# Two cross-attention layers over eight batches as one hand-synchronised five-engine pipeline, with projections, score maxima and output projections interleaved as numbered work items

A Trainium2 kernel in raw Bass, reviewed for correctness before it was run.

## The reference

~~~python
import numpy as np
import jax
import jax.numpy as jnp
def _softmax(x, axis=-1):
    return jax.nn.softmax(x, axis=axis)
def _gelu(x):
    return jax.nn.gelu(x, approximate=True)
def _silu(x):
    return jax.nn.silu(x)
def _sigmoid(x):
    return jax.nn.sigmoid(x)
def _layernorm(x, axis=-1, eps=1e-05):
    m = jnp.mean(x, axis=axis, keepdims=True)
    v = jnp.var(x, axis=axis, keepdims=True)
    return (x - m) / jnp.sqrt(v + eps)
def _scatter_add(tgt, idx, src, axis=0):
    return tgt.at[idx].add(src)
def _segment_sum(src, seg, n):
    return jax.ops.segment_sum(src, seg, n)
kernel_name = 'mk_xattn_seq_d2_seqx_r4_41b850'
def setup_inputs(seed: int=0):
    np.random.seed(seed)
    _w = jnp.asarray
    def _rec_inputs():
        import jax
        import jax.numpy as jnp
        _rk = jax.random.key(seed)
        x = -0.0002928 + 1 * jax.random.normal(jax.random.fold_in(_rk, 1), (8, 512, 256), jnp.float32)
        _lenS = 512 - jax.random.randint(jax.random.fold_in(_rk, 7), (8,), 0, max(1, 512 // 4) + 1, jnp.int32)
        _lenS2 = 1024 - jax.random.randint(jax.random.fold_in(_rk, 8), (8,), 0, max(1, 1024 // 4) + 1, jnp.int32)
        _ctx_1024P = jax.random.normal(jax.random.fold_in(_rk, 11), (8, 16, 256), jnp.float32)
        _ctx_1024c = jax.random.dirichlet(jax.random.fold_in(_rk, 511), 0.3 * jnp.ones((16,), jnp.float32), (8, 1024))
        _ctx_1024t = jnp.einsum('bsk,bkd->bsd', _ctx_1024c, _ctx_1024P)
        _ctx_1024t = _ctx_1024t * jax.lax.rsqrt(jnp.mean(jnp.square(_ctx_1024t)) + 1e-12) * 0.953939
        ctx_1024 = -1.39393e-06 + 0.999914 * (_ctx_1024t + 0.3 * jax.random.normal(jax.random.fold_in(_rk, 611), (8, 1024, 256), jnp.float32))
        return (x, ctx_1024)
    x, ctx_1024 = _rec_inputs()
    def _L0_xattn_setup():
        import jax, jax.numpy as jnp
        import numpy as np
        D_MODEL = 256
        N_HEADS = 16
        D_K = D_MODEL // N_HEADS
        LN_EPS = 1e-05
        def _attention(query, key_value, W_qkv, b_qkv, W_o, b_o, ln_gamma, ln_beta):
            B, Sq, _ = query.shape
            Skv = key_value.shape[1]
            Wq, Wk, Wv = (W_qkv[:D_MODEL], W_qkv[D_MODEL:2 * D_MODEL], W_qkv[2 * D_MODEL:])
            bq, bk, bv = (b_qkv[:D_MODEL], b_qkv[D_MODEL:2 * D_MODEL], b_qkv[2 * D_MODEL:])
            Q = (query @ Wq.T + bq).reshape(B, Sq, N_HEADS, D_K).transpose(0, 2, 1, 3)
            K = (key_value @ Wk.T + bk).reshape(B, Skv, N_HEADS, D_K).transpose(0, 2, 1, 3)
            V = (key_value @ Wv.T + bv).reshape(B, Skv, N_HEADS, D_K).transpose(0, 2, 1, 3)
            scores = jnp.einsum('bhqd,bhkd->bhqk', Q.astype(jnp.float32), K.astype(jnp.float32))
            scores = scores / np.sqrt(D_K)
            attn = jax.nn.softmax(scores, axis=-1)
            context = jnp.einsum('bhqk,bhkd->bhqd', attn, V.astype(jnp.float32)).astype(query.dtype)
            context = context.transpose(0, 2, 1, 3).reshape(B, Sq, D_MODEL)
            output = context @ W_o.T + b_o
            x = output + query
            mu = jnp.mean(x, axis=-1, keepdims=True)
            var = jnp.mean(jnp.square(x - mu), axis=-1, keepdims=True)
            return (x - mu) / jnp.sqrt(var + LN_EPS) * ln_gamma + ln_beta
        key = jax.random.key(seed)
        ks = jax.random.split(key, 8)
        B, Sq, Skv = (2, 512, 512)
        scale = 1.0 / np.sqrt(D_MODEL)
        return {'query': jax.random.normal(ks[0], (B, Sq, D_MODEL), dtype=jnp.float32), 'key_value': jax.random.normal(ks[1], (B, Skv, D_MODEL), dtype=jnp.float32), 'W_qkv': jax.random.normal(ks[2], (3 * D_MODEL, D_MODEL), dtype=jnp.float32) * scale, 'b_qkv': jax.random.normal(ks[3], (3 * D_MODEL,), dtype=jnp.float32) * 0.01, 'W_o': jax.random.normal(ks[4], (D_MODEL, D_MODEL), dtype=jnp.float32) * scale, 'b_o': jax.random.normal(ks[5], (D_MODEL,), dtype=jnp.float32) * 0.01, 'ln_gamma': jnp.ones((D_MODEL,), dtype=jnp.float32), 'ln_beta': jnp.zeros((D_MODEL,), dtype=jnp.float32)}
    _L0_xattn_all = _L0_xattn_setup()
    _L0_xattn_in = {k: v for k, v in _L0_xattn_all.items() if k in ('W_qkv', 'b_qkv', 'W_o', 'b_o', 'ln_gamma', 'ln_beta')}
    del _L0_xattn_all
    def _L1_xattn_setup():
        import jax, jax.numpy as jnp
        import numpy as np
        D_MODEL = 256
        NUM_HEADS = 16
        HEAD_DIM = D_MODEL // NUM_HEADS
        SCALE = HEAD_DIM ** (-0.5)
        LN_EPS = 1e-05
        Q_EPS = 1e-05
        def bit_quant(W):
            gamma = jnp.mean(jnp.abs(W))
            Wq = jnp.clip(jnp.round(W / (gamma + Q_EPS)), -1.0, 1.0) * gamma
            return W + jax.lax.stop_gradient(Wq - W)
        def layer_norm(x, gamma, beta):
            mu = jnp.mean(x, axis=-1, keepdims=True)
            var = jnp.mean(jnp.square(x - mu), axis=-1, keepdims=True)
            return (x - mu) * jax.lax.rsqrt(var + LN_EPS) * gamma + beta
        key = jax.random.key(seed)
        ks = jax.random.split(key, 8)
        B, T, T_ctx, C = (4, 256, 512, D_MODEL)
        w_std = C ** (-0.5)
        return {'x': jax.random.normal(ks[0], (B, T, C), jnp.float32), 'context': jax.random.normal(ks[1], (B, T_ctx, C), jnp.float32), 'Wq': jax.random.normal(ks[2], (C, C), jnp.float32) * w_std, 'bq': jnp.zeros((C,), jnp.float32), 'Wk': jax.random.normal(ks[3], (C, C), jnp.float32) * w_std, 'bk': jnp.zeros((C,), jnp.float32), 'Wv': jax.random.normal(ks[4], (C, C), jnp.float32) * w_std, 'bv': jnp.zeros((C,), jnp.float32), 'Wo': jax.random.normal(ks[5], (C, C), jnp.float32) * w_std, 'bo': jnp.zeros((C,), jnp.float32), 'ln_gamma': jnp.ones((C,), jnp.float32), 'ln_beta': jnp.zeros((C,), jnp.float32)}
    _L1_xattn_all = _L1_xattn_setup()
    _L1_xattn_in = {k: v for k, v in _L1_xattn_all.items() if k in ('Wq', 'bq', 'Wk', 'bk', 'Wv', 'bv', 'Wo', 'bo', 'ln_gamma', 'ln_beta')}
    del _L1_xattn_all
    return {'x': x, 'ctx_1024': ctx_1024, 'L0_xattn_W_qkv': _L0_xattn_in['W_qkv'], 'L0_xattn_b_qkv': _L0_xattn_in['b_qkv'], 'L0_xattn_W_o': _L0_xattn_in['W_o'], 'L0_xattn_b_o': _L0_xattn_in['b_o'], 'L0_xattn_ln_gamma': _L0_xattn_in['ln_gamma'], 'L0_xattn_ln_beta': _L0_xattn_in['ln_beta'], 'L1_xattn_Wq': _L1_xattn_in['Wq'], 'L1_xattn_bq': _L1_xattn_in['bq'], 'L1_xattn_Wk': _L1_xattn_in['Wk'], 'L1_xattn_bk': _L1_xattn_in['bk'], 'L1_xattn_Wv': _L1_xattn_in['Wv'], 'L1_xattn_bv': _L1_xattn_in['bv'], 'L1_xattn_Wo': _L1_xattn_in['Wo'], 'L1_xattn_bo': _L1_xattn_in['bo'], 'L1_xattn_ln_gamma': _L1_xattn_in['ln_gamma'], 'L1_xattn_ln_beta': _L1_xattn_in['ln_beta']}
def reference(x, ctx_1024, L0_xattn_W_qkv, L0_xattn_b_qkv, L0_xattn_W_o, L0_xattn_b_o, L0_xattn_ln_gamma, L0_xattn_ln_beta, L1_xattn_Wq, L1_xattn_bq, L1_xattn_Wk, L1_xattn_bk, L1_xattn_Wv, L1_xattn_bv, L1_xattn_Wo, L1_xattn_bo, L1_xattn_ln_gamma, L1_xattn_ln_beta):
    import jax
    import jax.numpy as jnp
    def _L0_xattn_ref(query, key_value, W_qkv, b_qkv, W_o, b_o, ln_gamma, ln_beta):
        import jax, jax.numpy as jnp
        import numpy as np
        D_MODEL = 256
        N_HEADS = 16
        D_K = D_MODEL // N_HEADS
        LN_EPS = 1e-05
        def _attention(query, key_value, W_qkv, b_qkv, W_o, b_o, ln_gamma, ln_beta):
            B, Sq, _ = query.shape
            Skv = key_value.shape[1]
            Wq, Wk, Wv = (W_qkv[:D_MODEL], W_qkv[D_MODEL:2 * D_MODEL], W_qkv[2 * D_MODEL:])
            bq, bk, bv = (b_qkv[:D_MODEL], b_qkv[D_MODEL:2 * D_MODEL], b_qkv[2 * D_MODEL:])
            Q = (query @ Wq.T + bq).reshape(B, Sq, N_HEADS, D_K).transpose(0, 2, 1, 3)
            K = (key_value @ Wk.T + bk).reshape(B, Skv, N_HEADS, D_K).transpose(0, 2, 1, 3)
            V = (key_value @ Wv.T + bv).reshape(B, Skv, N_HEADS, D_K).transpose(0, 2, 1, 3)
            scores = jnp.einsum('bhqd,bhkd->bhqk', Q.astype(jnp.float32), K.astype(jnp.float32))
            scores = scores / np.sqrt(D_K)
            attn = jax.nn.softmax(scores, axis=-1)
            context = jnp.einsum('bhqk,bhkd->bhqd', attn, V.astype(jnp.float32)).astype(query.dtype)
            context = context.transpose(0, 2, 1, 3).reshape(B, Sq, D_MODEL)
            output = context @ W_o.T + b_o
            x = output + query
            mu = jnp.mean(x, axis=-1, keepdims=True)
            var = jnp.mean(jnp.square(x - mu), axis=-1, keepdims=True)
            return (x - mu) / jnp.sqrt(var + LN_EPS) * ln_gamma + ln_beta
        return _attention(query, key_value, W_qkv, b_qkv, W_o, b_o, ln_gamma, ln_beta)
    def _L1_xattn_ref(x, context, Wq, bq, Wk, bk, Wv, bv, Wo, bo, ln_gamma, ln_beta):
        import jax, jax.numpy as jnp
        import numpy as np
        D_MODEL = 256
        NUM_HEADS = 16
        HEAD_DIM = D_MODEL // NUM_HEADS
        SCALE = HEAD_DIM ** (-0.5)
        LN_EPS = 1e-05
        Q_EPS = 1e-05
        def bit_quant(W):
            gamma = jnp.mean(jnp.abs(W))
            Wq = jnp.clip(jnp.round(W / (gamma + Q_EPS)), -1.0, 1.0) * gamma
            return W + jax.lax.stop_gradient(Wq - W)
        def layer_norm(x, gamma, beta):
            mu = jnp.mean(x, axis=-1, keepdims=True)
            var = jnp.mean(jnp.square(x - mu), axis=-1, keepdims=True)
            return (x - mu) * jax.lax.rsqrt(var + LN_EPS) * gamma + beta
        B, T, C = x.shape
        T_ctx = context.shape[1]
        residual = x
        xn = layer_norm(x, ln_gamma, ln_beta)
        q = xn @ bit_quant(Wq).T + bq
        k = context @ bit_quant(Wk).T + bk
        v = context @ bit_quant(Wv).T + bv
        q = q.reshape(B, T, NUM_HEADS, HEAD_DIM)
        k = k.reshape(B, T_ctx, NUM_HEADS, HEAD_DIM)
        v = v.reshape(B, T_ctx, NUM_HEADS, HEAD_DIM)
        scores = jnp.einsum('bqhd,bkhd->bhqk', q, k) * SCALE
        probs = jax.nn.softmax(scores, axis=-1)
        out = jnp.einsum('bhqk,bkhd->bqhd', probs, v).reshape(B, T, C)
        return residual + (out @ bit_quant(Wo).T + bo)
    x = _L0_xattn_ref(x, ctx_1024, L0_xattn_W_qkv, L0_xattn_b_qkv, L0_xattn_W_o, L0_xattn_b_o, L0_xattn_ln_gamma, L0_xattn_ln_beta)
    x = _L1_xattn_ref(x, ctx_1024, L1_xattn_Wq, L1_xattn_bq, L1_xattn_Wk, L1_xattn_bk, L1_xattn_Wv, L1_xattn_bv, L1_xattn_Wo, L1_xattn_bo, L1_xattn_ln_gamma, L1_xattn_ln_beta)
    return x
_drawn_inputs = setup_inputs
def setup_inputs(seed=0):
    import zlib
    import numpy as np
    out = dict(_drawn_inputs(seed))
    spreads = {'L0_xattn_ln_gamma': (1.0, 0.2),
     'L0_xattn_ln_beta': (0.0, 0.1),
     'L1_xattn_bq': (0.0, 0.8),
     'L1_xattn_bk': (0.0, 0.8),
     'L1_xattn_bv': (0.0, 0.1),
     'L1_xattn_bo': (0.0, 0.1),
     'L1_xattn_ln_gamma': (1.0, 0.6),
     'L1_xattn_ln_beta': (0.0, 0.8)}
    factors = {'L0_xattn_b_qkv': 6.668, 'L0_xattn_b_o': 6.335}
    for name, (base, spread) in spreads.items():
        noise = np.random.default_rng([zlib.crc32(name.encode()), seed]).standard_normal(out[name].shape)
        drawn = base * np.exp(spread * noise) if base else spread * noise
        out[name] = jnp.asarray(drawn.astype(out[name].dtype))
    for name, factor in factors.items():
        out[name] = (out[name] * factor).astype(out[name].dtype)
    return out
~~~

## The kernel

A first version; none has passed the check yet.

The kernel runs both cross-attention layers as sixteen units, one per layer and batch. While the score, exp and value matmuls of a unit run, it prepares the next unit's K, Q and V and the next group's row maxima and finishes the previous unit's output projection, residual and layer norm. Near-fp32 scores come from six bf16 partial products stacked on 96 contraction rows, plus two rows that carry the negated row maximum. The projections, score maxima and output projections are numbered work items that alternate between two PSUM banks, so the `work_full` and `work_done` counts follow from the item number, also inside the hardware loops. Layer 1 weights are ternary-quantised on the chip during the first unit.

~~~python
from contextlib import ExitStack
import concourse.bass as bass
from concourse import mybir
ALU = mybir.AluOpType
ACT = mybir.ActivationFunctionType
AX = mybir.AxisListType
F32 = mybir.dt.float32
BF16 = mybir.dt.bfloat16
P = 128
B, SQ, SK, D, H = 8, 512, 1024, 256, 16
DH = D // H
GH = 4
NG = H // GH
QB = SQ // P
KB = SK // P
NC = D // P
BANK = 512
KH = SK // BANK
K_PART = (0, 1, 2, 0, 1, 0)
Q_PART = (0, 0, 0, 1, 1, 2)
NT = len(K_PART)
ROWS = NT * DH
SROWS = ROWS + 2
LN_EPS = 1e-5
QUANT_EPS = 1e-5
SCALE = float(DH) ** -0.5
HALF_TILES = KH + 1
TILES = NC * HALF_TILES
NEXT_MAX = (6, 6, 5, 5, 5, 5, 0, 0)
Q, K, V, O = range(4)
def prep_items(layer):
    rows = [("xnT", c) for c in range(NC)] if layer == 1 else []
    return (rows + [("k", 0, 0), ("k", 0, 1), ("q", 0), ("v", 0)],
            [("v", 1), ("v", 2), ("v", 3)],
            [("k", 1, 0), ("k", 1, 1), ("q", 1)],
            [])
def max_items(g):
    return [("max", g, h, qb, kh) for h in range(GH) for qb in range(QB) for kh in range(KH)]
class Unit:
    def __init__(self, index, layer, batch, w0, parity, before, after):
        self.index, self.layer, self.batch = index, layer, batch
        self.w0, self.parity, self.before, self.after = w0, parity, before, after
        self.plan = {}
        for g in range(NG):
            todo = max_items((g + 1) % NG) if g + 1 < NG or after is not None else []
            late = [("maxT", (g + 1) % NG)] if todo else []
            if after is not None:
                late += prep_items(after)[g]
            if g == NG - 1 and before is not None:
                late += [("o", 0), ("o", 1)]
            for kb, n in enumerate(NEXT_MAX):
                self.plan[g, kb], todo = todo[:n], todo[n:]
            half = (len(late) + 1) // 2
            self.plan[g, KB - 2] += late[:half]
            self.plan[g, KB - 1] += late[half:]
        self.order = [item for at in sorted(self.plan) for item in self.plan[at]]
        self.number = {item: n for n, item in enumerate(self.order)}
    def work(self, item):
        return self.w0 + self.number[item]
    def slot(self, item):
        return (self.parity + self.number[item]) % 2
class Prologue(Unit):
    def __init__(self):
        self.index, self.layer, self.batch, self.w0, self.parity = -1, 0, -1, 0, 0
        self.before, self.after = None, 0
        self.order = [i for group in prep_items(0) for i in group] + max_items(0) + [("maxT", 0)]
        self.number = {item: n for n, item in enumerate(self.order)}
def plan_units():
    prologue = Prologue()
    w = len(prologue.order)
    entries = []
    for layer in range(2):
        for batch in (0, 1, B - 1):
            before = None if layer == 0 and batch == 0 else (0 if batch == 0 else layer)
            after = (1 if layer == 0 else None) if batch == B - 1 else layer
            n = len(Unit(0, layer, batch, 0, 0, before, after).order)
            entries.append((layer, batch, w, n, before, after))
            w += n * (B - 2 if batch == 1 else 1)
            assert batch != 1 or n % 2 == 0
    return prologue, entries
def xattn_two_layers(nc, a, out):
    x_in = {0: a["x"], 1: nc.dram_tensor("layer0_out", (B, SQ, D), F32, kind="Internal").ap()}
    x_out = {0: x_in[1], 1: out}
    prologue, entries = plan_units()
    def run_units(eng, body):
        for layer, batch, w, n, before, after in entries:
            if batch == 1:
                with eng.Fori(1, B - 1) as i:
                    body(Unit(i + layer * B if layer else i, layer, i, (i - 1) * n + w, w % 2, before, after))
            else:
                body(Unit(layer * B + batch, layer, batch, w, w % 2, before, after))
    def wait(eng, sem, count):
        if not isinstance(count, int) or count > 0:
            eng.wait_ge(sem, count)
    def settle(eng):
        eng.wait_ge(const_in, N_CONST * 16)
    with ExitStack() as ctx:
        def sb(name, shape, dt=F32):
            return ctx.enter_context(nc.sbuf_tensor(name, shape, dt))
        def sem(name):
            return ctx.enter_context(nc.semaphore(name))
        k6 = sb("k6", [P, H, SK], BF16)
        q6 = sb("q6", [P, H, SQ], BF16)
        vx = sb("vx", [P, NG, KB, GH, 2 * DH])
        probs = sb("probs", [P, 2, GH, SQ])
        ctx_t = sb("ctx_t", [P, NC, SK])
        x_t = sb("x_t", [P, NC, SQ])
        full = sb("full", [P, 2, BANK])
        rest = sb("rest", [P, BANK])
        ks = sb("ks", [P, NC, 3, SK], BF16)
        qs = sb("qs", [P, NC, 3, SQ], BF16)
        vs = sb("vs", [P, KB, D])
        rows = sb("rows", [P, QB, D])
        rows_n = sb("rows_n", [P, QB, D])
        o_raw = sb("o_raw", [P, 2, SQ])
        num = sb("num", [P, SQ])
        den = sb("den", [P, SQ])
        rden = sb("rden", [P, SQ])
        attn_t = sb("attn_t", [P, NC, SQ])
        res = sb("res", [P, QB, D])
        resb = sb("resb", [P, QB, D])
        y = sb("y", [P, QB, D])
        fin = sb("fin", [P, QB, D])
        negmax = sb("negmax", [P, KH, GH * QB])
        nm = sb("nm", [P, GH * QB])
        nm_parts = sb("nm_parts", [P, 2, GH * QB], BF16)
        nm_t = sb("nm_t", [2 * GH * QB, P], BF16)
        stats = sb("stats", [P, 2, QB, 6])
        mv = sb("mv", [P, 2, QB, 2])
        var = sb("var", [P, 2, QB])
        rstd = sb("rstd", [P, 2, QB])
        wts = sb("wts", [P, 2, 4, NC, D])
        absum = sb("absum", [P, 4])
        gam = sb("gam", [P, 4])
        thr = sb("thr", [P, 2, 4])
        tern = sb("tern", [P, 2, NC, D])
        ones = sb("ones", [P, P])
        eye = sb("eye", [P, P])
        eyeb = sb("eyeb", [P, P], BF16)
        mhalf = sb("mhalf", [P, QB])
        bqk = sb("bqk", [P, 2, 2, NC])
        bv = sb("bv", [P, 2, D])
        bo = sb("bo", [P, 2, D])
        ln0 = sb("ln0", [P, 2, D])
        ln1 = sb("ln1", [P, 2, NC])
        ps = ctx.enter_context(nc.psum_tensor("ps", [P, 2, 2 * BANK], F32))
        pw = ctx.enter_context(nc.psum_tensor("pw", [P, 2, BANK], F32))
        po = ctx.enter_context(nc.psum_tensor("po", [P, 2, BANK], F32))
        const_in = sem("const_in")
        wts_in = [sem(f"wts_in{l}") for l in range(2)]
        ctx_in = sem("ctx_in")
        x_t_in = sem("x_t_in")
        rows_in = sem("rows_in")
        res_in = sem("res_in")
        restacked = [sem(f"restacked{g}") for g in range(NG)]
        max_placed = sem("max_placed")
        o_moved = [sem(f"o_moved{p}") for p in range(2)]
        stored = sem("stored")
        consts_set = sem("consts_set")
        ones_set = sem("ones_set")
        abs_summed = sem("abs_summed")
        total_ready = sem("total_ready")
        quant_link = sem("quant_link")
        work_full = sem("work_full")
        work_done = sem("work_done")
        scores_full = sem("scores_full")
        probs_ready = sem("probs_ready")
        pv_done = sem("pv_done")
        o_copied = sem("o_copied")
        high_done = sem("high_done")
        split_link = sem("split_link")
        split_done = sem("split_done")
        v_placed = sem("v_placed")
        max_link = sem("max_link")
        max_split = sem("max_split")
        attn_link = sem("attn_link")
        attn_ready = sem("attn_ready")
        resb_ready = sem("resb_ready")
        stat_link = sem("stat_link")
        var_ready = sem("var_ready")
        norm_link = sem("norm_link")
        fin_ready = sem("fin_ready")
        rstat_link = sem("rstat_link")
        rvar_ready = sem("rvar_ready")
        rnorm_link = sem("rnorm_link")
        rows_ready = sem("rows_ready")
        block = ctx.enter_context(nc.Block())
        N_CONST = 9
        W_LAST = entries[-1][2] + entries[-1][3]
        W_END = W_LAST + 2
        def rows_of(dram, batch):
            return dram[batch].rearrange("(t p) d -> p t d", p=P)
        @block.sync
        def _(sp):
            def load_inputs(layer, batch):
                sp.dma_start(ctx_t[:], a["ctxT"][batch].rearrange("(c p) n -> p c n", p=P)).then_inc(ctx_in, 16)
                if layer == 0:
                    sp.dma_start(x_t[:], a["xT"][batch].rearrange("(c p) n -> p c n", p=P)).then_inc(x_t_in, 16)
            def restack(index, g):
                half, lane = g // 2, 64 * (g % 2)
                sp.wait_ge(split_done, index * TILES + (half + 1) * HALF_TILES)
                for t in range(NT):
                    sp.dma_start(k6[DH * t:DH * t + DH, GH * g:GH * g + GH, :],
                                 ks[lane:lane + 64, half, K_PART[t], :]).then_inc(restacked[g], 16)
                    sp.dma_start(q6[DH * t:DH * t + DH, GH * g:GH * g + GH, :],
                                 qs[lane:lane + 64, half, Q_PART[t], :]).then_inc(restacked[g], 16)
            def place_max(u, g):
                sp.wait_ge(work_done, u.work(("maxT", g)) + 1)
                sp.dma_start(q6[ROWS:SROWS, GH * g:GH * g + GH, :], nm_t[:, :]).then_inc(max_placed, 16)
            def move_o(index, g):
                sp.wait_ge(o_copied, index * NG + g + 1)
                wait(sp, attn_ready, index * NC + g // 2)
                lane = 64 * (g % 2)
                for c, t in ((0, num), (1, den)):
                    sp.dma_start(t[lane:lane + 64, :], o_raw[c:P:2, g % 2, :]).then_inc(o_moved[g % 2], 16)
            def load_residual(index, layer, batch):
                wait(sp, resb_ready, index)
                if layer == 1:
                    sp.wait_ge(stored, batch * 16 + 16)
                settle(sp)
                sp.dma_start(res[:], rows_of(x_in[layer], batch)).then_inc(res_in, 16)
            load_inputs(0, 0)
            sp.dma_start(bqk[:].rearrange("p l k c -> p (l k c)"), a["bqk"]).then_inc(const_in, 16)
            sp.dma_start(eye[:], a["eye"]).then_inc(const_in, 16)
            for l in range(2):
                sp.dma_start(bv[:, l, :], a["bv"][l:l + 1, :].to_broadcast([P, D])).then_inc(const_in, 16)
                sp.dma_start(bo[:, l, :], a["bo"][l:l + 1, :].to_broadcast([P, D])).then_inc(const_in, 16)
                sp.dma_start(ln0[:, l, :], a["ln0"][l:l + 1, :].to_broadcast([P, D])).then_inc(const_in, 16)
            sp.dma_start(ln1[:].rearrange("p k c -> p (k c)"), a["ln1"]).then_inc(const_in, 16)
            for g in range(NG):
                restack(0, g)
            place_max(prologue, 0)
            def unit(u):
                U = u.index
                if u.after is not None:
                    sp.wait_ge(work_done, u.w0)
                    settle(sp)
                    next_batch = 0 if u.after != u.layer else u.batch + 1
                    load_inputs(u.after, next_batch)
                    if u.after == 1:
                        if u.layer == 1:
                            sp.wait_ge(rows_ready, U - (B - 1))
                        sp.wait_ge(stored, next_batch * 16 + 16)
                        settle(sp)
                        sp.dma_start(rows[:], rows_of(x_in[1], next_batch)).then_inc(rows_in, 16)
                if u.before is not None:
                    last_batch = B - 1 if u.before != u.layer else u.batch - 1
                    move_o(U - 1, NG - 1)
                    sp.wait_ge(scores_full, U * (NG * KB * 2))
                    restack(U, NG - 1)
                    load_residual(U - 1, u.before, last_batch)
                for g in range(NG):
                    if g > 0:
                        move_o(U, g - 1)
                        if u.after is not None:
                            sp.wait_ge(scores_full, U * (NG * KB * 2) + g * KB * 2)
                            restack(U + 1, g - 1)
                    if g + 1 < NG or u.after is not None:
                        place_max(u, (g + 1) % NG)
                if u.before is not None:
                    if u.before == 0:
                        sp.wait_ge(fin_ready, U)
                    else:
                        sp.wait_ge(work_done, u.work(("o", 1)) + 1)
                    settle(sp)
                    sp.dma_start(rows_of(x_out[u.before], last_batch), fin[:]).then_inc(stored, 16)
            run_units(sp, unit)
            move_o(2 * B - 1, NG - 1)
            load_residual(2 * B - 1, 1, B - 1)
            sp.wait_ge(work_done, W_END)
            sp.dma_start(rows_of(out, B - 1), fin[:]).then_inc(stored, 16)
            sp.wait_ge(stored, 2 * B * 16)
        @block.tensor
        def _(pe):
            def start_work(u, item):
                wait(pe, work_done, u.work(item) - 1)
                return pw[:, u.slot(item), :]
            def o_proj(dst, layer, o):
                for j in range(2):
                    qb = 2 * o + j
                    for c in range(NC):
                        mm = nc.tensor.matmul(dst[:, D * j:D * j + D], attn_t[:, c, P * qb:P * qb + P],
                                              wts[:, layer, O, c, :], start=(c == 0), stop=(c == NC - 1))
                return mm
            def work(u, item):
                dst = start_work(u, item)
                kind, nl, U = item[0], u.after, u.index
                if kind == "max":
                    _, g, h, qb, kh = item
                    if (h, qb, kh) == (0, 0, 0):
                        pe.wait_ge(restacked[g], (U + (g == 0)) * (2 * NT * 16) + 2 * NT * 16)
                    s = GH * g + h
                    mm = nc.tensor.matmul(dst, q6[0:ROWS, s, P * qb:P * qb + P],
                                          k6[0:ROWS, s, BANK * kh:BANK * kh + BANK], start=True, stop=True)
                elif kind == "maxT":
                    pe.wait_ge(max_split, U * NG + (item[1] or NG) + 1)
                    mm = nc.tensor.transpose(dst.bitcast(BF16)[0:2 * GH * QB, 0:P],
                                             nm_parts[:].rearrange("p k n -> p (k n)"), eyeb[:])
                elif kind == "xnT":
                    pe.wait_ge(rows_ready, U - (B - 1) + 1)
                    for qb in range(QB):
                        mm = nc.tensor.transpose(dst[:, P * qb:P * qb + P],
                                                 rows_n[:, qb, P * item[1]:P * item[1] + P], eye[:])
                elif kind == "k":
                    _, half, kh = item
                    if (half, kh) == (0, 0):
                        pe.wait_ge(ctx_in, U * 16 + 32)
                    for c in range(NC):
                        mm = nc.tensor.matmul(dst, wts[:, nl, K, c, P * half:P * half + P],
                                              ctx_t[:, c, BANK * kh:BANK * kh + BANK],
                                              start=(c == 0), stop=(c == NC - 1))
                elif kind == "q":
                    half = item[1]
                    if half == 0:
                        if nl == 0:
                            pe.wait_ge(x_t_in, U * 16 + 32)
                        else:
                            pe.wait_ge(work_done, u.work(("xnT", NC - 1)) + 1)
                    for c in range(NC):
                        mm = nc.tensor.matmul(dst, wts[:, nl, Q, c, P * half:P * half + P], x_t[:, c, :],
                                              start=(c == 0), stop=(c == NC - 1))
                elif kind == "v":
                    for j in range(2):
                        kb = 2 * item[1] + j
                        for c in range(NC):
                            mm = nc.tensor.matmul(dst[:, D * j:D * j + D], ctx_t[:, c, P * kb:P * kb + P],
                                                  wts[:, nl, V, c, :], start=(c == 0), stop=(c == NC - 1))
                else:
                    if item[1] == 0:
                        pe.wait_ge(attn_ready, U * NC)
                    mm = o_proj(dst, u.before, item[1])
                mm.then_inc(work_full, 1)
            def scores(u, g, kb, p):
                step = u.index * (NG * KB) + (g * KB + kb)
                if kb == 0 and p == 0:
                    pe.wait_ge(max_placed, (u.index * NG + g + 1) * 16)
                wait(pe, probs_ready, step * 2 + (p - 1))
                for j in range(2):
                    s = GH * g + 2 * p + j
                    mm = nc.tensor.matmul(ps[:, p, BANK * j:BANK * j + BANK],
                                          k6[0:SROWS, s, P * kb:P * kb + P], q6[0:SROWS, s, :],
                                          start=True, stop=True)
                mm.then_inc(scores_full, 1)
            def values(index, g, kb):
                if kb == 0:
                    pe.wait_ge(v_placed, index * NG + g + 1)
                    wait(pe, o_copied, index * NG + (g - 1))
                pe.wait_ge(probs_ready, index * (NG * KB * 2) + (g * KB + kb + 1) * 2)
                for h in range(GH):
                    mm = nc.tensor.matmul(po[32 * h:32 * h + 32, g % 2, :], vx[:, g, kb, h, :],
                                          probs[:, kb % 2, h, :], start=(kb == 0), stop=(kb == KB - 1))
                mm.then_inc(pv_done, 1)
            pe.wait_ge(const_in, N_CONST * 16)
            pe.wait_ge(wts_in[0], 4 * 16)
            pe.wait_ge(consts_set, 1)
            for item in prologue.order:
                work(prologue, item)
            pe.wait_ge(abs_summed, 4)
            nc.tensor.matmul(po[:, 1, 0:4], ones[:], absum[:], start=True, stop=True).then_inc(total_ready, 1)
            def unit(u):
                for g in range(NG):
                    for kb in range(KB):
                        items = u.plan[g, kb]
                        third = (len(items) + 2) // 3
                        scores(u, g, kb, 0)
                        for item in items[:third]:
                            work(u, item)
                        scores(u, g, kb, 1)
                        for item in items[third:2 * third]:
                            work(u, item)
                        if kb > 0:
                            values(u.index, g, kb - 1)
                        elif g > 0:
                            values(u.index, g - 1, KB - 1)
                        elif u.before is not None:
                            values(u.index - 1, NG - 1, KB - 1)
                        for item in items[2 * third:]:
                            work(u, item)
            run_units(pe, unit)
            values(2 * B - 1, NG - 1, KB - 1)
            pe.wait_ge(attn_ready, 2 * B * NC)
            for o in range(2):
                pe.wait_ge(work_done, W_LAST + o - 1)
                o_proj(pw[:, (W_LAST + o) % 2, :], 1, o).then_inc(work_full, 1)
        @block.scalar
        def _(act):
            for l in range(2):
                for m in range(4):
                    act.dma_start(wts[:, l, m, :, :], a["wts"][l, m].rearrange("(c p) n -> p c n", p=P)
                                  ).then_inc(wts_in[l], 16)
            def copy_o(index, g):
                act.wait_ge(pv_done, index * (NG * KB) + (g + 1) * KB)
                wait(act, o_moved[g % 2], (index * NC + g // 2) * 32)
                nc.scalar.copy(o_raw[:, g % 2, :], po[:, g % 2, :]).then_inc(o_copied, 1)
            def unit(u):
                for g in range(NG):
                    for kb in range(KB):
                        step = u.index * (NG * KB) + (g * KB + kb)
                        wait(act, pv_done, step - 1)
                        for p in range(2):
                            act.wait_ge(scores_full, step * 2 + (p + 1))
                            nc.scalar.activation(probs[:, kb % 2, 2 * p:2 * p + 2, :].rearrange("p h n -> p (h n)"),
                                                 ps[:, p, :], ACT.Exp, scale=SCALE).then_inc(probs_ready, 1)
                        if kb == 0 and g > 0:
                            copy_o(u.index, g - 1)
                        elif kb == 0 and u.before is not None:
                            copy_o(u.index - 1, NG - 1)
            run_units(act, unit)
            copy_o(2 * B - 1, NG - 1)
        @block.vector
        def _(dve):
            nc.vector.memset(ones[:], 1.0)
            nc.vector.memset(mhalf[:], -0.5)
            nc.vector.memset(k6[ROWS:SROWS, :, :], 1.0)
            nc.vector.memset(vx[:, :, :, :, 1:2 * DH:2], 1.0)
            dve.wait_ge(const_in, N_CONST * 16)
            nc.vector.tensor_copy(eyeb[:], eye[:]).then_inc(consts_set, 1)
            def work(u, item):
                src = pw[:, u.slot(item), :]
                kind, nl, U, n = item[0], u.after, u.index, u.work(item)
                dve.wait_ge(work_full, n + 1)
                if kind == "max":
                    _, g, h, qb, kh = item
                    nc.vector.tensor_reduce(negmax[:, kh, QB * h + qb:QB * h + qb + 1], src, AX.X, ALU.max,
                                            negate=True).then_inc(work_done, 1)
                    if (h, qb, kh) == (GH - 1, QB - 1, KH - 1):
                        split_max(u, g, n + 1)
                elif kind == "maxT":
                    wait(dve, max_placed, (U * NG + (item[1] or NG)) * 16)
                    nc.vector.tensor_copy(nm_t[:], src.bitcast(BF16)[0:2 * GH * QB, 0:P]).then_inc(work_done, 1)
                elif kind == "xnT":
                    c = item[1]
                    nc.vector.tensor_scalar(x_t[:, c, :], src, ln1[:, 0, c:c + 1], ln1[:, 1, c:c + 1],
                                            ALU.mult, ALU.add).then_inc(work_done, 1)
                elif kind in "kq":
                    half, kh = item[1], item[2] if kind == "k" else KH
                    parts = ks[:, half, :, BANK * kh:BANK * kh + BANK] if kind == "k" else qs[:, half, :, :]
                    at = half * HALF_TILES + kh
                    wait(dve, split_done, (U + 1) * TILES + (at - 1))
                    b = K if kind == "k" else Q
                    nc.vector.tensor_scalar(full[:, at % 2, :], src, bqk[:, nl, b, half:half + 1], None,
                                            ALU.add).then_inc(work_done, 1)
                    dve.wait_ge(work_done, n + 1)
                    nc.vector.tensor_copy(parts[:, 0, :], full[:, at % 2, :]).then_inc(high_done, 1)
                elif kind == "v":
                    if item[1] == 0:
                        wait(dve, v_placed, (U + 1) * NG)
                    nc.vector.tensor_tensor(vs[:, 2 * item[1]:2 * item[1] + 2, :],
                                            src.rearrange("p (j n) -> p j n", j=2),
                                            bv[:, nl:nl + 1, :].to_broadcast([P, 2, D]),
                                            ALU.add).then_inc(work_done, 1)
                else:
                    empty_o(src, u.before, U, item[1])
                    if item[1] == 1 and u.before == 0:
                        variance(y, 0, u.work(item) + 1, stat_link, (U - 1) * 5, var_ready)
            def empty_o(src, layer, index, o):
                if o == 0:
                    dve.wait_ge(resb_ready, index)
                    if layer == 0:
                        wait(dve, fin_ready, index - 1)
                    else:
                        dve.wait_ge(stored, (index - 1) * 16)
                dst = y if layer == 0 else fin
                nc.vector.tensor_tensor(dst[:, 2 * o:2 * o + 2, :], src.rearrange("p (j n) -> p j n", j=2),
                                        resb[:, 2 * o:2 * o + 2, :], ALU.add).then_inc(work_done, 1)
            def variance(t, s, n, link, at, ready):
                if n is not None:
                    dve.wait_ge(work_done, n)
                for qb in range(QB):
                    nc.vector.bn_stats(stats[:, s, qb, :], t[:, qb, :]).then_inc(link, 1)
                dve.wait_ge(link, at + QB)
                settle(dve)
                for qb in range(QB):
                    last = nc.vector.bn_aggr(mv[:, s, qb, :], stats[:, s, qb, :])
                last.then_inc(link, 1)
                dve.wait_ge(link, at + QB + 1)
                nc.vector.tensor_scalar(var[:, s, :], mv[:, s, :, 1], LN_EPS, None, ALU.add).then_inc(ready, 1)
            def split_max(u, g, n):
                count = u.index * NG + (g or NG)
                dve.wait_ge(work_done, n)
                nc.vector.tensor_tensor(nm[:], negmax[:, 0, :], negmax[:, 1, :], ALU.min).then_inc(max_link, 1)
                dve.wait_ge(max_link, count * 2 + 1)
                nc.vector.tensor_copy(nm_parts[:, 0, :], nm[:]).then_inc(max_link, 1)
                dve.wait_ge(max_link, count * 2 + 2)
                nc.vector.tensor_tensor(nm_parts[:, 1, :], nm[:], nm_parts[:, 0, :],
                                        ALU.subtract).then_inc(max_split, 1)
            def normalize_attn(index, half):
                for p in range(2):
                    dve.wait_ge(o_moved[p], (index * NC + half + 1) * 32)
                nc.vector.reciprocal(rden[:], den[:]).then_inc(attn_link, 1)
                dve.wait_ge(attn_link, index * NC + half + 1)
                nc.vector.tensor_tensor(attn_t[:, half, :], num[:], rden[:], ALU.mult).then_inc(attn_ready, 1)
            for item in prologue.order:
                work(prologue, item)
            dve.wait_ge(wts_in[1], 4 * 16)
            for m in range(4):
                nc.vector.tensor_reduce(absum[:, m:m + 1], wts[:, 1, m, :, :].rearrange("p c n -> p (c n)"),
                                        AX.X, ALU.add, apply_absolute_value=True).then_inc(abs_summed, 1)
            dve.wait_ge(total_ready, 1)
            nc.vector.tensor_scalar(gam[:], po[:, 1, 0:4], 1.0 / (D * D), None, ALU.mult).then_inc(quant_link, 1)
            dve.wait_ge(quant_link, 1)
            for s, sign in ((0, 0.5), (1, -0.5)):
                nc.vector.tensor_scalar(thr[:, s, :], gam[:], QUANT_EPS, sign, ALU.add, ALU.mult
                                        ).then_inc(quant_link, 1)
            def quantize(m):
                at = 3 + 5 * m
                w = wts[:, 1, m, :, :]
                g1 = gam[:, m:m + 1]
                dve.wait_ge(quant_link, at)
                nc.vector.tensor_scalar(tern[:, 0], w, thr[:, 0, m:m + 1], g1, ALU.is_gt, ALU.mult
                                        ).then_inc(quant_link, 1)
                nc.vector.tensor_scalar(tern[:, 1], w, thr[:, 1, m:m + 1], g1, ALU.is_lt, ALU.mult
                                        ).then_inc(quant_link, 1)
                dve.wait_ge(quant_link, at + 2)
                nc.vector.tensor_tensor(tern[:, 0], tern[:, 0], tern[:, 1], ALU.subtract).then_inc(quant_link, 1)
                dve.wait_ge(quant_link, at + 3)
                nc.vector.tensor_tensor(tern[:, 0], tern[:, 0], w, ALU.subtract).then_inc(quant_link, 1)
                dve.wait_ge(quant_link, at + 4)
                nc.vector.tensor_tensor(w, w, tern[:, 0], ALU.add).then_inc(quant_link, 1)
            def unit(u):
                for g in range(NG):
                    for kb in range(KB):
                        for item in u.plan[g, kb]:
                            work(u, item)
                        if g == 0 and kb == 1 and u.after == 1:
                            count = u.index - (B - 1)
                            dve.wait_ge(rows_in, count * 16 + 16)
                            variance(rows, 1, None, rstat_link, count * 5, rvar_ready)
                        if g == 0 and kb == 4 and u.before is not None:
                            normalize_attn(u.index - 1, 1)
                        if g == 2 and kb == 4:
                            normalize_attn(u.index, 0)
                        if kb == 5 and u.before is None:
                            quantize(g)
            run_units(dve, unit)
            normalize_attn(2 * B - 1, 1)
            for o in range(2):
                dve.wait_ge(work_full, W_LAST + o + 1)
                empty_o(pw[:, (W_LAST + o) % 2, :], 1, 2 * B, o)
        @block.gpsimd
        def _(pool):
            def split(index, at):
                half, kh = at // HALF_TILES, at % HALF_TILES
                parts = ks[:, half, :, BANK * kh:BANK * kh + BANK] if kh < KH else qs[:, half, :, :]
                t = full[:, at % 2, :]
                n = index * TILES + at
                pool.wait_ge(high_done, n + 1)
                wait(pool, split_done, n)
                nc.gpsimd.tensor_tensor(rest[:], t, parts[:, 0, :], ALU.subtract).then_inc(split_link, 1)
                pool.wait_ge(split_link, n * 2 + 1)
                settle(pool)
                nc.gpsimd.tensor_copy(parts[:, 1, :], rest[:]).then_inc(split_link, 1)
                pool.wait_ge(split_link, n * 2 + 2)
                nc.gpsimd.tensor_tensor(parts[:, 2, :], rest[:], parts[:, 1, :], ALU.subtract
                                        ).then_inc(split_done, 1)
            def place_v(g):
                settle(pool)
                nc.gpsimd.tensor_copy(vx[:, g, :, :, 0:2 * DH:2],
                                      vs[:, :, GH * DH * g:GH * DH * (g + 1)].rearrange(
                                          "p k (h d) -> p k h d", h=GH)).then_inc(v_placed, 1)
            def add_bias(index, layer):
                pool.wait_ge(res_in, index * 16 + 16)
                nc.gpsimd.tensor_tensor(resb[:], res[:], bo[:, layer:layer + 1, :].to_broadcast([P, QB, D]),
                                        ALU.add).then_inc(resb_ready, 1)
            def standardize(dst, src, s, link, at, ready=None):
                nc.gpsimd.tensor_tensor(rstd[:, s, :], var[:, s, :], mhalf[:], ALU.pow).then_inc(link, 1)
                pool.wait_ge(link, at + 1)
                settle(pool)
                for qb in range(QB):
                    last = nc.gpsimd.tensor_scalar(dst[:, qb, :], src[:, qb, :], mv[:, s, qb, 0:1],
                                                   rstd[:, s, qb:qb + 1], ALU.subtract, ALU.mult)
                last.then_inc(ready or link, 1)
            pool.wait_ge(const_in, N_CONST * 16)
            for at in range(TILES):
                split(0, at)
            pool.wait_ge(consts_set, 1)
            pool.wait_ge(work_done, prologue.work(("v", 3)) + 1)
            for g in range(NG):
                place_v(g)
            def unit(u):
                U = u.index
                if u.before is not None:
                    pool.wait_ge(pv_done, U * (NG * KB))
                    place_v(NG - 1)
                if u.after == 1:
                    pool.wait_ge(rvar_ready, U - (B - 1) + 1)
                    pool.wait_ge(work_done, u.w0)
                    standardize(rows_n, rows, 1, rnorm_link, U - (B - 1), rows_ready)
                if u.after is not None:
                    for at in range(HALF_TILES):
                        split(U + 1, at)
                if u.before is not None:
                    pool.wait_ge(work_done, u.w0)
                    add_bias(U - 1, u.before)
                if u.after is not None:
                    pool.wait_ge(work_done, u.work(("v", 3)) + 1)
                    for g in range(2):
                        pool.wait_ge(pv_done, U * (NG * KB) + (g + 1) * KB)
                        place_v(g)
                    for at in range(HALF_TILES, TILES):
                        split(U + 1, at)
                    pool.wait_ge(pv_done, U * (NG * KB) + 3 * KB)
                    place_v(2)
                if u.before == 0:
                    pool.wait_ge(var_ready, U)
                    standardize(y, y, 0, norm_link, (U - 1) * 3)
                    pool.wait_ge(norm_link, (U - 1) * 3 + 2)
                    nc.gpsimd.tensor_tensor(y[:], y[:], ln0[:, 0:1, :].to_broadcast([P, QB, D]), ALU.mult
                                            ).then_inc(norm_link, 1)
                    pool.wait_ge(norm_link, (U - 1) * 3 + 3)
                    wait(pool, stored, (U - 1) * 16)
                    nc.gpsimd.tensor_tensor(fin[:], y[:], ln0[:, 1:2, :].to_broadcast([P, QB, D]), ALU.add
                                            ).then_inc(fin_ready, 1)
            run_units(pool, unit)
            pool.wait_ge(work_done, W_LAST)
            add_bias(2 * B - 1, 1)
def kernel(**inputs):
    import numpy as np
    import concourse.bacc as _bacc
    from concourse import mybir as _mybir
    from concourse.bass_utils import run_bass_kernel_spmd as _run
    i = {k: np.asarray(v) for k, v in inputs.items()}
    perm = np.arange(D).reshape(NC, 2, GH, DH).transpose(0, 1, 3, 2).reshape(-1)
    w0 = i["L0_xattn_W_qkv"]
    b0 = i["L0_xattn_b_qkv"]
    wts = np.stack([
        np.stack([w0[:D][perm].T, w0[D:2 * D][perm].T, w0[2 * D:].T, i["L0_xattn_W_o"].T]),
        np.stack([i["L1_xattn_Wq"][perm].T, i["L1_xattn_Wk"][perm].T, i["L1_xattn_Wv"].T, i["L1_xattn_Wo"].T]),
    ])
    bqk = np.stack([b0[:D][perm], b0[D:2 * D][perm], i["L1_xattn_bq"][perm], i["L1_xattn_bk"][perm]])
    arrays = {
        "x": i["x"],
        "xT": i["x"].transpose(0, 2, 1),
        "ctxT": i["ctx_1024"].transpose(0, 2, 1),
        "wts": wts,
        "bqk": bqk.reshape(4 * NC, P).T,
        "bv": np.stack([b0[2 * D:], i["L1_xattn_bv"]]),
        "bo": np.stack([i["L0_xattn_b_o"], i["L1_xattn_bo"]]),
        "ln0": np.stack([i["L0_xattn_ln_gamma"], i["L0_xattn_ln_beta"]]),
        "ln1": np.stack([i["L1_xattn_ln_gamma"], i["L1_xattn_ln_beta"]]).reshape(2 * NC, P).T,
        "eye": np.eye(P, dtype=np.float32),
    }
    nc = _bacc.Bacc("TRN2", target_bir_lowering=False, num_devices=1)
    feeds, args = {}, {}
    for name, v in arrays.items():
        v = np.ascontiguousarray(v)
        feeds[f"in_{name}"] = v
        args[name] = nc.dram_tensor(f"in_{name}", v.shape, _mybir.dt.from_np(v.dtype), kind="ExternalInput").ap()
    out = nc.dram_tensor("out_0", (B, SQ, D), _mybir.dt.float32, kind="ExternalOutput").ap()
    xattn_two_layers(nc, args, out)
    r = _run(nc, [feeds], core_ids=[0])
    return r.results[0]["out_0"]
~~~

## The check

The check is the build for the chip, then a run in the instruction-level simulator with its race detector on. The run must end, and the outputs must be finite and agree with the reference within bounds. The ways it can end:

A. it passes
B. a data race: two accesses to the same memory (SBUF, PSUM or DRAM) that nothing orders, a PSUM bank conflict among them
C. a semaphore race: a wait that different increments can meet, or an increment or clear that is not ordered with a wait and can change what the wait sees
D. deadlock or hang: instructions wait on each other for ever, whether the build finds the cycle, the simulator stops, or the run times out
E. NaN or inf turns up in an output or on the way
F. wrong values: finite, but they differ from the reference by more than the check allows
G. a read of memory that was never written or still holds another tile's data, or an access out of bounds
H. the build refuses the kernel: no space, an operand or instruction that the hardware rules do not allow, or a check of the builder such as low-precision accumulation
I. the chip stops the program with an error

## The review, before the run

**Space.** SBUF adds up to roughly 190 KiB per partition, under the usable 208 KiB. PSUM is `ps` 4 banks, `pw` 2 and `po` 2, which is exactly 8.

**Work items.** The prologue has 43 items. Layer 0 units have 142, 144 (six times) and 146. Layer 1 units have 146, 146 (six times) and 101, so `W_LAST` is 2318. Loop units have an even count, so slot parity holds. Item n waits for `work_done` of n-1, which frees its bank. Each item increments `work_full` and `work_done` once.

**Scores and values.** `step * 2 + (p - 1)` frees `ps[:, p]`. `pv_done >= step - 1` frees `probs[:, kb % 2]`. `o_copied` at `index * NG + (g - 1)` frees the `po` bank. All three are right.

**Restack.** Each group gets 12 DMAs of 16, so 192 per unit, and the PE waits for the full 192. Overwriting `k6` and `q6` is guarded by `scores_full`. Rewriting `ks` and `qs` is ordered through `restacked`, the max items and `work_full`. The permutation puts partition 64*lane + 4d + h at (d, h), which is the destination order.

**Maxima.** The flat order of `nm_t` (k, h, qb, column) equals that of `q6[96:98]`. The `max_placed` and `max_split` counts start correctly with U = -1.

**Split.** `full`, `rest`, `high_done` and `split_done` agree for all six tiles per unit.

**V.** `v_placed` and `pv_done` protect `vs` and `vx`. Even columns hold V and odd columns hold ones, and `move_o` separates them into natural order.

**Residual and norm.** `resb_ready`, `fin_ready`, `stored`, `stat_link` (5 per unit) and `norm_link` (3 per unit) add up. DRAM reads of layer 0 output wait for `stored`.

**Quantisation.** `quant_link` runs as 3 + 5m. Strict comparisons match rounding a half to even.

**Deadlock.** No cycle was found in the SP, Pool and DVE orders, including the tail after the last unit.

**Least trust: the lifetime of `attn_t`.** It is one buffer, `sb("attn_t", [P, NC, SQ])`, with two halves. The previous unit's result is complete after `normalize_attn(u.index - 1, 1)` at g = 0, kb = 4 of unit U. The current unit then overwrites half 0:

`if g == 2 and kb == 4: normalize_attn(u.index, 0)`

The projection that consumes the previous unit's result is planned by

`if g == NG - 1 and before is not None: late += [("o", 0), ("o", 1)]`

This puts `o` at g = 3, kb 6 and 7, which is after that overwrite. `o_proj` sums over `c in range(NC)`, so it multiplies `attn_t[:, 0]` of unit U with `attn_t[:, 1]` of unit U-1.

Its only guard is `pe.wait_ge(attn_ready, U * NC)`, which is a lower bound. For U = 1 it asks for 2, and the count already stands at 3 because half 0 of unit 1 has been normalised. Nothing delays the DVE write until the projection has read.

The order is also fixed. The PE's `start_work` for `o` waits for `work_done` of g = 3 items, which the DVE issues after that normalisation. A race report is therefore unlikely: the access is ordered, but in the wrong order.

Every unit except the last gets heads 0 to 7 from the following batch, or for layer 0's last batch from layer 1's first. Only the final projection after the loops sees matching halves, and its layer 0 input is already wrong. The numbers stay finite, since both halves are proper softmax averages. Half of the attention width from another batch is far more than rounding.

**Smaller doubts.** DMAs with unequal shapes but equal element counts, partition step 2 in `o_raw[c:P:2]`, `pow` on GpSimd and register-valued waits could each be refused by the builder. Some same-engine orderings rely on in-order completion (the memsets before `consts_set`), and a strict race detector might object.

Chances: A 3%, B 5%, C 2%, D 3%, E 1%, F 78%, G 2%, H 5%, I 1%.
Forecast: F.

## The result

The version gave wrong values.

~~~text
output 0 (8, 512, 256): relative error 4.780e-01 (under 2e-2 is asked for); farthest at (5, 182, 226): -0.1825316846370697 for -2.9272475242614746
~~~

## The repair

A later version passed the same check. Against the failing version:

~~~diff
--- before.py
+++ after.py
@@ -31,8 +31,8 @@
 def prep_items(layer):
     rows = [("xnT", c) for c in range(NC)] if layer == 1 else []
     return (rows + [("k", 0, 0), ("k", 0, 1), ("q", 0), ("v", 0)],
-            [("v", 1), ("v", 2), ("v", 3)],
-            [("k", 1, 0), ("k", 1, 1), ("q", 1)],
+            [("v", 1), ("v", 2)],
+            [("k", 1, 0), ("k", 1, 1), ("q", 1), ("v", 3)],
             [])
 def max_items(g):
     return [("max", g, h, qb, kh) for h in range(GH) for qb in range(QB) for kh in range(KH)]
@@ -46,7 +46,7 @@
             late = [("maxT", (g + 1) % NG)] if todo else []
             if after is not None:
                 late += prep_items(after)[g]
-            if g == NG - 1 and before is not None:
+            if g == 1 and before is not None:
                 late += [("o", 0), ("o", 1)]
             for kb, n in enumerate(NEXT_MAX):
                 self.plan[g, kb], todo = todo[:n], todo[n:]
@@ -89,11 +89,6 @@
                     body(Unit(i + layer * B if layer else i, layer, i, (i - 1) * n + w, w % 2, before, after))
             else:
                 body(Unit(layer * B + batch, layer, batch, w, w % 2, before, after))
-    def wait(eng, sem, count):
-        if not isinstance(count, int) or count > 0:
-            eng.wait_ge(sem, count)
-    def settle(eng):
-        eng.wait_ge(const_in, N_CONST * 16)
     with ExitStack() as ctx:
         def sb(name, shape, dt=F32):
             return ctx.enter_context(nc.sbuf_tensor(name, shape, dt))
@@ -184,6 +179,14 @@
         rvar_ready = sem("rvar_ready")
         rnorm_link = sem("rnorm_link")
         rows_ready = sem("rows_ready")
+        settled = {e: sem(f"settled_{e}") for e in ("sp", "dve", "pool")}
+        def settle(eng, name):
+            eng.sem_inc(settled[name], 1)
+        def wait(eng, sem, count):
+            if not isinstance(count, int) or count > 0:
+                eng.wait_ge(sem, count)
+                if eng is nc.sync and not isinstance(count, int):
+                    settle(eng, "sp")
         block = ctx.enter_context(nc.Block())
         N_CONST = 9
         W_LAST = entries[-1][2] + entries[-1][3]
@@ -198,17 +201,17 @@
                     sp.dma_start(x_t[:], a["xT"][batch].rearrange("(c p) n -> p c n", p=P)).then_inc(x_t_in, 16)
             def restack(index, g):
                 half, lane = g // 2, 64 * (g % 2)
-                sp.wait_ge(split_done, index * TILES + (half + 1) * HALF_TILES)
+                wait(sp, split_done, index * TILES + (half + 1) * HALF_TILES)
                 for t in range(NT):
                     sp.dma_start(k6[DH * t:DH * t + DH, GH * g:GH * g + GH, :],
                                  ks[lane:lane + 64, half, K_PART[t], :]).then_inc(restacked[g], 16)
                     sp.dma_start(q6[DH * t:DH * t + DH, GH * g:GH * g + GH, :],
                                  qs[lane:lane + 64, half, Q_PART[t], :]).then_inc(restacked[g], 16)
             def place_max(u, g):
-                sp.wait_ge(work_done, u.work(("maxT", g)) + 1)
+                wait(sp, work_done, u.work(("maxT", g)) + 1)
                 sp.dma_start(q6[ROWS:SROWS, GH * g:GH * g + GH, :], nm_t[:, :]).then_inc(max_placed, 16)
             def move_o(index, g):
-                sp.wait_ge(o_copied, index * NG + g + 1)
+                wait(sp, o_copied, index * NG + g + 1)
                 wait(sp, attn_ready, index * NC + g // 2)
                 lane = 64 * (g % 2)
                 for c, t in ((0, num), (1, den)):
@@ -216,8 +219,7 @@
             def load_residual(index, layer, batch):
                 wait(sp, resb_ready, index)
                 if layer == 1:
-                    sp.wait_ge(stored, batch * 16 + 16)
-                settle(sp)
+                    wait(sp, stored, batch * 16 + 16)
                 sp.dma_start(res[:], rows_of(x_in[layer], batch)).then_inc(res_in, 16)
             load_inputs(0, 0)
             sp.dma_start(bqk[:].rearrange("p l k c -> p (l k c)"), a["bqk"]).then_inc(const_in, 16)
@@ -233,43 +235,40 @@
             def unit(u):
                 U = u.index
                 if u.after is not None:
-                    sp.wait_ge(work_done, u.w0)
-                    settle(sp)
+                    wait(sp, work_done, u.w0)
                     next_batch = 0 if u.after != u.layer else u.batch + 1
                     load_inputs(u.after, next_batch)
                     if u.after == 1:
                         if u.layer == 1:
-                            sp.wait_ge(rows_ready, U - (B - 1))
-                        sp.wait_ge(stored, next_batch * 16 + 16)
-                        settle(sp)
+                            wait(sp, rows_ready, U - (B - 1))
+                        wait(sp, stored, next_batch * 16 + 16)
                         sp.dma_start(rows[:], rows_of(x_in[1], next_batch)).then_inc(rows_in, 16)
                 if u.before is not None:
                     last_batch = B - 1 if u.before != u.layer else u.batch - 1
                     move_o(U - 1, NG - 1)
-                    sp.wait_ge(scores_full, U * (NG * KB * 2))
+                    wait(sp, scores_full, U * (NG * KB * 2))
                     restack(U, NG - 1)
                     load_residual(U - 1, u.before, last_batch)
                 for g in range(NG):
                     if g > 0:
                         move_o(U, g - 1)
                         if u.after is not None:
-                            sp.wait_ge(scores_full, U * (NG * KB * 2) + g * KB * 2)
+                            wait(sp, scores_full, U * (NG * KB * 2) + g * KB * 2)
                             restack(U + 1, g - 1)
                     if g + 1 < NG or u.after is not None:
                         place_max(u, (g + 1) % NG)
                 if u.before is not None:
                     if u.before == 0:
-                        sp.wait_ge(fin_ready, U)
+                        wait(sp, fin_ready, U)
                     else:
-                        sp.wait_ge(work_done, u.work(("o", 1)) + 1)
-                    settle(sp)
+                        wait(sp, work_done, u.work(("o", 1)) + 1)
                     sp.dma_start(rows_of(x_out[u.before], last_batch), fin[:]).then_inc(stored, 16)
             run_units(sp, unit)
             move_o(2 * B - 1, NG - 1)
             load_residual(2 * B - 1, 1, B - 1)
-            sp.wait_ge(work_done, W_END)
+            wait(sp, work_done, W_END)
             sp.dma_start(rows_of(out, B - 1), fin[:]).then_inc(stored, 16)
-            sp.wait_ge(stored, 2 * B * 16)
+            wait(sp, stored, 2 * B * 16)
         @block.tensor
         def _(pe):
             def start_work(u, item):
@@ -469,7 +468,7 @@
                 for qb in range(QB):
                     nc.vector.bn_stats(stats[:, s, qb, :], t[:, qb, :]).then_inc(link, 1)
                 dve.wait_ge(link, at + QB)
-                settle(dve)
+                settle(dve, "dve")
                 for qb in range(QB):
                     last = nc.vector.bn_aggr(mv[:, s, qb, :], stats[:, s, qb, :])
                 last.then_inc(link, 1)
@@ -548,13 +547,13 @@
                 wait(pool, split_done, n)
                 nc.gpsimd.tensor_tensor(rest[:], t, parts[:, 0, :], ALU.subtract).then_inc(split_link, 1)
                 pool.wait_ge(split_link, n * 2 + 1)
-                settle(pool)
+                settle(pool, "pool")
                 nc.gpsimd.tensor_copy(parts[:, 1, :], rest[:]).then_inc(split_link, 1)
                 pool.wait_ge(split_link, n * 2 + 2)
                 nc.gpsimd.tensor_tensor(parts[:, 2, :], rest[:], parts[:, 1, :], ALU.subtract
                                         ).then_inc(split_done, 1)
             def place_v(g):
-                settle(pool)
+                settle(pool, "pool")
                 nc.gpsimd.tensor_copy(vx[:, g, :, :, 0:2 * DH:2],
                                       vs[:, :, GH * DH * g:GH * DH * (g + 1)].rearrange(
                                           "p k (h d) -> p k h d", h=GH)).then_inc(v_placed, 1)
@@ -565,7 +564,7 @@
             def standardize(dst, src, s, link, at, ready=None):
                 nc.gpsimd.tensor_tensor(rstd[:, s, :], var[:, s, :], mhalf[:], ALU.pow).then_inc(link, 1)
                 pool.wait_ge(link, at + 1)
-                settle(pool)
+                settle(pool, "pool")
                 for qb in range(QB):
                     last = nc.gpsimd.tensor_scalar(dst[:, qb, :], src[:, qb, :], mv[:, s, qb, 0:1],
                                                    rstd[:, s, qb:qb + 1], ALU.subtract, ALU.mult)
@@ -592,15 +591,6 @@
                 if u.before is not None:
                     pool.wait_ge(work_done, u.w0)
                     add_bias(U - 1, u.before)
-                if u.after is not None:
-                    pool.wait_ge(work_done, u.work(("v", 3)) + 1)
-                    for g in range(2):
-                        pool.wait_ge(pv_done, U * (NG * KB) + (g + 1) * KB)
-                        place_v(g)
-                    for at in range(HALF_TILES, TILES):
-                        split(U + 1, at)
-                    pool.wait_ge(pv_done, U * (NG * KB) + 3 * KB)
-                    place_v(2)
                 if u.before == 0:
                     pool.wait_ge(var_ready, U)
                     standardize(y, y, 0, norm_link, (U - 1) * 3)
@@ -611,6 +601,13 @@
                     wait(pool, stored, (U - 1) * 16)
                     nc.gpsimd.tensor_tensor(fin[:], y[:], ln0[:, 1:2, :].to_broadcast([P, QB, D]), ALU.add
                                             ).then_inc(fin_ready, 1)
+                if u.after is not None:
+                    for at in range(HALF_TILES, TILES):
+                        split(U + 1, at)
+                    pool.wait_ge(work_done, u.work(("v", 3)) + 1)
+                    for g in range(NG - 1):
+                        pool.wait_ge(pv_done, U * (NG * KB) + (g + 1) * KB)
+                        place_v(g)
             run_units(pool, unit)
             pool.wait_ge(work_done, W_LAST)
             add_bias(2 * B - 1, 1)
~~~

## Which parts matter

Each of these was run through the same check:

- only the part of the repair at lines 219 to 244 (from `sp.wait_ge(stored, batch * 16 + 16)`) of the failing version: gave wrong values, as before
- only the part of the repair at lines 249 to 265 (from `sp.wait_ge(scores_full, U * (NG * KB * 2))`) of the failing version: gave wrong values, as before
- the repair without its part at lines 34 to 96 (from `[("v", 1), ("v", 2), ("v", 3)],`) of the failing version: deadlocked ("DeadlockException: Deadlock detected! / simulate(): machine quiescent with 15 timeline(s) still parked — deadlock: /   core 0 I-10951: parked on SemWait { wait: SyncWait { sync_type: semaphore, id: 136, ant_name: Some("var_ready"), wait_mode: sem_ge_reg, wait_value: None, wait_reg: Some("Pool_Pool_run_units_fori_10875_i_snap_10878") }, receive_overhead_ns: 35 }")

## Why

**The fault.** `attn_t = sb("attn_t", [P, NC, SQ])` is one buffer for all units. Half 0 holds heads 0 to 7 and half 1 holds heads 8 to 15. Three events in unit U touch it:

1. At g = 0, kb = 4 the DVE completes the previous unit's result with `normalize_attn(u.index - 1, 1)`.
2. At g = 2, kb = 4 it overwrites half 0 with the current unit's heads: `normalize_attn(u.index, 0)`.
3. At g = 3, kb 6 and 7, the PE projects the previous unit. The place comes from `if g == NG - 1 and before is not None:` followed by `late += [("o", 0), ("o", 1)]`.

`o_proj` accumulates over `c in range(NC)`. It therefore adds half 0 of unit U to half 1 of unit U-1.

The guard `pe.wait_ge(attn_ready, U * NC)` is only a lower bound. For U = 1 it asks for 2. The count is already 3: unit 0 half 0, unit 0 half 1, unit 1 half 0.

The order is fixed, which fits the absence of a race report. `start_work` waits until the item two before `o` 0 is emptied. In units with a successor that is a g = 3 maximum. In the last unit it is a g = 2 maximum at kb 5. Both follow the overwrite in the DVE's program order.

All sixteen units but the last are projected this way. The last has matching halves, but its input is already a wrong layer 0 output. Both halves are softmax averages, so the result stays finite. That fits "relative error 4.780e-01" against a bound of 2e-2.

**What removes it.** The line is `if g == 1 and before is not None:`. The projection now lies at g = 1, kb 7 (kb 6 and 7 in the last unit). That is after the previous unit's half 1 (g = 0, kb 4) and before the overwrite (g = 2, kb 4). This is a cure, since both halves read now belong to one unit.

**What goes with it.** `("v", 3)` moves from g = 1 to g = 2, and the Pool now runs the residual norm before split tiles 3 to 5 and the `place_v` calls for groups 0 to 2. By reading, the `("v", 3)` move needs the Pool reorder. With the old Pool order, the Pool would wait for `("v", 3)` before split tile 3, while the DVE needs that tile at `("q", 1)`, which now precedes `("v", 3)` (not run).

The reverse pairing was run: the new Pool order without the plan change deadlocked.
- In Pool code order, `pool.wait_ge(var_ready, U)` stands before the split of tiles 3 to 5.
- In DVE code order, `("q", 1)` at g = 2 waits for `split_done` at `(U + 1) * TILES + 4`, which includes tile 3. It stands before the g = 3 `o` items, whose `variance` call raises `var_ready`.
- So the Pool waits for the DVE's later `variance`, and the DVE waits for the Pool's later split.

The message names the `var_ready` wait. The DVE's place is read from the code.

**What has nothing to do with it.** The two sync-engine parts, at lines 219 to 244 and 249 to 265, were each run alone and the values stayed wrong. Replacing `settle`'s repeated wait on `const_in` by `sem_inc` does not touch the order of `attn_t`.

**Not settled.** The `g == 1` line was not run alone; by reading, it should suffice with the old `("v", 3)` place and the old Pool order. No run shows whether the new `settle` is needed. The deadlocked run says nothing about values.

## On a chip

Yes. The semaphores and the DVE's program order force the same wrong sequence on a chip, so this fault would give the same mixed halves, finite, and would raise no error of its own. This rests on the kernel's code; no chip run is shown.

## The review in hindsight

The review was right in both cause and letter. The deciding step was to place the three accesses to `attn_t` on the (g, kb) grid and to compare `attn_ready` with its wait: "For U = 1 it asks for 2, and the count already stands at 3". It then asked whether the order was fixed, and so chose wrong values over a race.

One sentence there is too broad: "The PE's `start_work` for `o` waits for `work_done` of g = 3 items". In the last unit `after` is None, so `todo` is empty at g = 3 and no maximum lies before `o` there. The item two before `o` 0 is the last g = 2 maximum, at kb 5. The DVE issues it after the normalisation at kb 4, so the conclusion holds for that unit too.

## What to carry to other kernels

When a pipeline finishes the previous trip's work inside the current trip, write down for each single-copy buffer when the current trip first overwrites it, and check that the late reader comes before that and that a wait makes the overwrite follow the read. A `wait_ge` on a ready count shows at most that the data was produced, not that it is still there; compare the count actually reached with the count asked for. A fully ordered overwrite need not appear as a race, as here, where the check reported only wrong values. When one engine's steps are reordered, trace again the other engines' waits on those steps: this repair without its plan change deadlocked.
